# A change to a kernel

A Trainium2 kernel in raw Bass. Each change is traced through the code before it is run; then its result is given, and at the end why.

## The inputs

From the reference program:

~~~python
kernel_name = 'mk_early_fusion_d2_tok_img256_r4_63069a'
~~~

The reference program's inputs, by name, type and shape:

~~~text
x: float32 [8, 64, 64, 64]
txt: float32 [8, 128, 64]
L0_tok_Wq: float32 [64, 64]
L0_tok_bq: float32 [64]
L0_tok_Wk: float32 [64, 64]
L0_tok_bk: float32 [64]
L0_tok_Wv: float32 [64, 64]
L0_tok_bv: float32 [64]
L0_tok_Wo: float32 [64, 64]
L0_tok_bo: float32 [64]
L0_attn_Win: float32 [64, 64]
L0_attn_bin_: float32 [64]
L0_attn_Wout: float32 [64, 64]
L0_attn_bout: float32 [64]
L0_attn_A: float32 [4, 64, 64]
L0_attn_Bm: float32 [4, 64, 64]
L0_attn_Cm: float32 [4, 64, 64]
L0_attn_Dm: float32 [4, 64, 64]
L0_ffn_attention_mask: float32 [8, 1, 1, 1024]
L0_ffn_wr: float32 [64, 1]
L0_ffn_br: float32 [1]
L0_ffn_w1: float32 [64, 256]
L0_ffn_b1: float32 [256]
L0_ffn_w2: float32 [256, 64]
L0_ffn_b2: float32 [64]
L1_attn_Wq: float32 [64, 256]
L1_attn_Wk: float32 [64, 256]
L1_attn_Wv: float32 [64, 256]
L1_attn_Wo: float32 [256, 64]
L1_attn_bo: float32 [64]
L1_ffn_Wr: float32 [64, 64]
L1_ffn_br: float32 [64]
L1_ffn_W1: float32 [64, 64, 128]
L1_ffn_b1: float32 [64, 128]
L1_ffn_W2: float32 [64, 128, 64]
L1_ffn_b2: float32 [64, 64]
~~~

## The kernel

This version passes the check below. Parts that the changes do not touch are left out, as marked.

~~~python
import numpy as np
import concourse.bass as bass
from concourse import mybir
from contextlib import ExitStack
F32 = mybir.dt.float32
BF16 = mybir.dt.bfloat16
I32 = mybir.dt.int32
U32 = mybir.dt.uint32
ALU = mybir.AluOpType
ACT = mybir.ActivationFunctionType
AX = mybir.AxisListType
B, D, IMG = 8, 64, 64
GS, NH = 8, 8
WIN = (IMG // GS) ** 2
KWIN = GS * GS
TXT = 128
T = WIN + TXT
TOK = B * T
PAIRS = B // 2
CHUNKS = WIN // 2
CK = 16
L = T // CK
NPAIR = L // 2
SSM_LAYERS = 4
EPS = 1e-5
HID = 4 * D
CAP = T // 2 - 1
AH, AD = 8, 32
HALF = T // 2
TILES = TOK // HALF
UNIT = 4 * HALF
UNITS = 6 * B
E, EH = 64, 128
EW = EH + D
BLK = 64
NBLK = (2 * TOK + E * (BLK - 1)) // BLK // 8 * 8 + 8
GB = 8
GROUPS = NBLK // GB
SLOTS = NBLK * BLK
WTOK = [("ident", 128), ("tok_WqT", 128), ("tok_Wk", 128), ("tok_WvT", 128), ("tok_WoT", 128),
        ("tok_bq", 1), ("tok_bk", 1), ("tok_bv", 1), ("tok_bo", 1), ("headsel", 16), ("headsel8", 8), ("mean", 1)]
WA = [("A", 64), ("AT", 64), ("BB", 128), ("C", 64)]
WSSM = [("WinT", 128), ("bin", 64), ("WoutT", 128), ("bout", 64)] + [(f"DT{l}", 128) for l in range(SSM_LAYERS)]
WFFN = [("wr", 64), ("br", 1), ("w1", HID), ("b1", 2), ("w2", 128), ("b2", 64), ("sameb", 128), ("isck", CK)]
WEXP = [("Wo", 2 * D), ("bo", D), ("Wr", E), ("rbr", E)]
WMOE = [("b2", D), ("before_e", E), ("upto_e", E), ("iota_m", NBLK), ("steps", TOK // BLK), ("ones", 128)]
WBIT = [("before", 128), ("ones_b", 128), ("iota_e", E)]
def offsets(cols):
    at, out = 0, {}
    for name, n in cols:
        out[name] = (at, n)
        at += n
    return out, at
def build(nc, d, out, stage=9):
    with ExitStack() as ctx:
        def sb(name, shape, dt=F32):
            return ctx.enter_context(nc.sbuf_tensor(name, shape, dt))
        def sem(name):
            return ctx.enter_context(nc.semaphore(name))
        def packed(name, cols, parts=128):
            at, n = offsets(cols)
            t = sb("w_" + name, [parts, n])
            return t, (lambda key: t[:, at[key][0]:at[key][0] + at[key][1]])
        bank = [ctx.enter_context(nc.psum_tensor(f"bank{i}", [128, 512], F32)) for i in range(8)]
        img_tok = nc.dram_tensor("tokens_in", (B, T, D), F32, kind="Internal").ap()
        w_tok, wt = packed("tok", WTOK)
# ... lines 67 to 69 left out
        ident = wt("ident")
        def wa(key, l):
            at, n = offsets(WA)[0][key]
            return w_a[:, l, at:at + n]
        big = sb("big", [128, 3 * IMG * IMG])
        pixels = [big[:, IMG * IMG * u:IMG * IMG * (u + 1)] for u in range(3)]
        xw = [sb(f"windows{u}", [128, WIN, KWIN]) for u in range(2)]
        xT = [sb(f"xT{u}", [128, CHUNKS * 128]) for u in range(2)]
        q_mean = sb("q_mean", [128, PAIRS, WIN])
        heads = sb("heads", [128, 6 * 512])
        q_head = heads[:, 0:1024].rearrange("p (n j) -> p n j", j=16)
        qk_sb = heads[:, 1024:2048]
        qb_sb = sb("qb_sb", [128, 8])
        sT_sb = sb("sT_sb", [128, CHUNKS, 16])
        sc_sb = sb("sc_sb", [128, 8, 64])
# ... lines 85 to 88 left out
        cx_sb = heads[:, 2048:2560].rearrange("p (n h) -> p n h", h=8)
        vm_sb = heads[:, 2560:3072].rearrange("p (n h) -> p n h", h=8)
        ctx_sb = sb("ctx_sb", [128, WIN])
        hT_sb = sb("hT_sb", [128, WIN])
        hn_sb = sb("hn_sb", [64, PAIRS, 128])
        Z = sb("Z", [64, SSM_LAYERS, L, 65])
        pw = sb("pw", [64, 6, SSM_LAYERS, 2, 64])
        R = sb("R", [64, SSM_LAYERS, 4, L])
        KZ = sb("KZ", [128, SSM_LAYERS, 2 * L])
        WS = sb("WS", [128, SSM_LAYERS, NPAIR, 64])
# ... lines 99 to 124 left out
        XS = sb("XS", [64, 4, B, CK])
        x2 = over(0, [128, L, D])
        G = over(0, [128, 2, 2, NPAIR * 128])
# ... lines 128 to 141 left out
        QT = over(3, [128, 2, 2, T])
        KT = over(3, [128, 2, 2, 4, T])
        V = over(4, [HALF, 2, 2, AH, AD + 1])
        S = over(5, [HALF, 3, UNIT])
        S_max = over(1, [HALF, 3, 4])
        PT = over(4, [HALF, 2, UNIT])
# ... lines 148 to 153 left out
        x_slots = nc.dram_tensor("x_slots", (SLOTS, D), F32, kind="Internal").ap()
        y_slots = nc.dram_tensor("y_slots", (SLOTS, D), F32, kind="Internal").ap()
# ... lines 156 to 169 left out
        OH = over(4, [128, 3, L, E], BF16)
# ... lines 171 to 176 left out
        end = sb("end", [64, 1])
# ... lines 178 to 181 left out
        def wb(key):
            at, n = offsets(WBIT)[0][key]
            return w_bit[:, at:at + n]
        def we(key):
            at, n = offsets(WEXP)[0][key]
            return w_exp[:, at:at + n]
        s = {n: sem(n) for n in """wssm_in txt_in consts_set dve_own cbar_ps pow_ps pow_ready z_ps z_ready mt_ps mt_ready r_ps r_ready
            xw_ready q_ready qp_ps qhead_ready qk_ps qk_ready qb_ready xT_ps xT_ready sT_ps sT_ready sc_ps centered
            exped probs pT_ps pT_ready cx_ps cx_ready v_ps ctx_ready o_ps hT_ready hn_ps hn_ready ln_centered
            ln_squared ln_var ln_rstd u_ready uT_ps uTa_ready uTb_ready lin_ps f_ps x_copied xs_ready c_ps y_ready
            gelu_ready hLb_ready wout_ps h_ready ff1_ps ff1_ready ff2_ps wexp_ready wall_ps wall_ready x3_ready xN_ps
# ... lines 193 to 202 left out
        xs = [sem(f"pixels{p}_in") for p in range(PAIRS)]
        LATE = 16 * (6 if stage >= 5 else 4)
        LEVELS = [(2, 1, 1), (4, 2, 2), (8, 4, 4), (12, 8, 4), (24, 12, 12), (48, 24, 24)]
        AT = {m: i for i, (m, _, _) in enumerate(LEVELS)}
        WROW = 2 * L
        def nat(m, l):
            return wa("A", l) if m == 1 else pw[:, AT[m], l, 0, :]
        def tra(m, l):
            return wa("AT", l) if m == 1 else pw[:, AT[m], l, 1, :]
        def flat(t):
            return t[:, :, :].rearrange("p i h -> p (i h)")
        def half_bank(t, k):
            return t[:, 0:8, :] if k == 0 else t[:, 8:L, :]
        def bank_tokens(k, two):
            n = 8 if k == 0 else L - 8
            return bank[two + k][:, 0:64 * n].rearrange("p (i h) -> p i h", h=D)
        def mt_bank(l):
            return 1 + 2 * (l % 3)
        def rows(k):
            return 8 if k == 0 else L - 8
        def unit_shape(n):
            return (4, HALF) if n % 3 == 0 else (2, T)
        def unit_of(n):
            slot = n % 6
            return 4 * (slot // 3) + (0, 0, 2)[slot % 3], int(slot % 3 > 0)
        def tokens_of(k):
            return xN[:, :, :, 4 * k:4 * k + 4].rearrange("p b k i -> p (b k) i")
        block = ctx.enter_context(nc.Block())
        @block.sync
        def _(sp):
            sp.dma_start(w_tok[:, :], d["w_tok"]).then_inc(s["first_in"], 16)
            sp.dma_start(w_a[:, :, :], d["w_a"]).then_inc(s["first_in"], 16)
            for p in range(PAIRS):
                if p >= 3:
                    sp.wait_ge(s["xw_ready"], 8 * (p - 2))
                sp.dma_start(pixels[p % 3][:, :], d["x"][2 * p:2 * p + 2].rearrange("b c w h -> (b c) (w h)"))\
                    .then_inc(xs[p], 16)
            sp.dma_start(img_tok[:, WIN:T, :], d["txt"]).then_inc(s["txt_in"], 16)
            sp.dma_start(w_ssm[:, :], d["w_ssm"]).then_inc(s["wssm_in"], 16)
            sp.dma_start(w_ffn[:, :], d["w_ffn"]).then_inc(s["ffn_in"], 16)
            sp.dma_start(earlier[:, :, :], d["earlier"]).then_inc(s["ffn_in"], 16)
            for p in range(PAIRS):
                sp.wait_ge(s["hn_ready"], p + 1)
                sp.dma_start(img_tok[2 * p:2 * p + 2, 0:WIN, :].rearrange("b n c -> n b c"),
                             hn_sb[:, p, :].rearrange("n (b c) -> n b c", b=2)).then_inc(s["res_out"], 16)
            sp.wait_ge(s["res_out"], 16 * PAIRS)
            sp.wait_ge(s["txt_in"], 16)
            sp.dma_start(flat(hL), img_tok.rearrange("b (k i) h -> (b k) (i h)", i=L)).then_inc(s["res_in"], 16)
            if stage >= 4:
# ... lines 252 to 293 left out
            if stage <= 3:
                sp.wait_ge(s["h2_ready"] if stage == 3 else s["h_ready"] if stage == 2 else s["res_in"], 1 if stage > 1 else 16)
                sp.dma_start(out.rearrange("b (k i) h -> (b k) (i h)", i=L), flat(hL)).then_inc(s["out_done"], 16)
                sp.wait_ge(s["out_done"], 16)
        @block.gpsimd
        def _(pool):
            pool.memset(zero[:, :], 0.0).then_inc(s["zero_set"], 1)
            pool.memset(pT_sb[:, :, :, :], 0.0).then_inc(s["consts_set"], 1)
            pool.memset(KZ[:, :, :], 0.0).then_inc(s["consts_set"], 1)
            pool.memset(XS[:, :, :, :], 0.0).then_inc(s["consts_set"], 1)
            pool.memset(mhalf[:, :], -0.5).then_inc(s["consts_set"], 1)
            for p in range(PAIRS):
                pool.wait_ge(xs[p], 16)
                if p >= 2:
                    pool.wait_ge(s["sT_ps"], p - 1)
                    pool.wait_ge(s["q_ready"], p - 1)
                for gw in range(8):
                    pool.tensor_copy(xw[p % 2][:, 8 * gw:8 * gw + 8, :].rearrange("p gh (r s) -> p gh r s", r=GS),
                                     pixels[p % 3][:, 512 * gw:512 * gw + 512].rearrange("p (r gh s) -> p gh r s", r=GS, gh=8))\
                        .then_inc(s["xw_ready"], 1)
            pool.wait_ge(s["consts_set"], 4)
            if stage < 2:
                return
            def inv_std(n):
                pool.wait_ge(s["ln_var"], n + 1)
                pool.tensor_tensor(rstd[:, :], ln_v[:, :], mhalf[:, 0:L], ALU.pow).then_inc(s["ln_rstd"], 1)
            inv_std(0)
            pool.wait_ge(s["ln_centered"], 1)
            pool.wait_ge(s["wssm_in"], 16)
            pool.tensor_tensor(flat(hL).rearrange("p (i h) -> p i h", h=D), hL[:, :, :],
                               ws("bout").unsqueeze(1).broadcast_to([128, L, D]), ALU.add).then_inc(s["hLb_ready"], 1)
            for n in range(1, 6):
                inv_std(n)
            if stage < 3:
                return
            inv_std(6)
            pool.wait_ge(s["x2_ready"], 1)
            pool.tensor_tensor(hs[:, :, :], hL[:, :, :], x2[:, :, :], ALU.add).then_inc(s["hx_ready"], 1)
            if stage < 4:
                return
            inv_std(7)
            pool.memset(KT[:, :, :, :, :], 0.0).then_inc(s["ones_set"], 1)
            pool.memset(V[:, :, :, :, AD:AD + 1], 1.0).then_inc(s["ones_set"], 1)
            pool.wait_ge(s["res_in"], 32)
            pool.wait_ge(s["late_in"], LATE)
            pool.tensor_tensor(hN[:, :, :], hN[:, :, :], we("bo")[0:HALF, :].unsqueeze(1).broadcast_to([HALF, TILES, D]),
                               ALU.add).then_inc(s["hb_ready"], 1)
            if stage < 5:
                return
            inv_std(8)
            pool.wait_ge(s["h3_ready"], B)
            pool.wait_ge(s["ln_rstd"], 9)
            pool.memset(xT_sb[64:65, :, :], 1.0).then_inc(s["moe_consts"], 1)
            pool.wait_ge(s["slots_zeroed"], 16)
            pool.wait_ge(s["addr_ready"], 1)
            for k in range(2):
                for i in range(L):
                    pool.indirect_dma_start(x_slots, bass.IndirectOffsetOnAxis(addr[:, k, i:i + 1], 0), x4[:, i, :], None)\
                        .then_inc(scattered[(12 * k + i) // 4], 16)
            pool.wait_ge(s["y_stored"], 1)
            for i in range(L):
                for k in range(2):
                    pool.indirect_dma_start(y_back[:, k, i, :], None, y_slots, bass.IndirectOffsetOnAxis(addr[:, k, i:i + 1], 0))\
                        .then_inc(gathered[i // 2], 16)
        @block.scalar
        def _(act):
            copy = nc.scalar.copy
            for n in range(len(LEVELS)):
                act.wait_ge(s["pow_ps"], n + 1)
                copy(pw[:, n, :, :, :].rearrange("p l a n -> p (l a n)"), bank[0][0:64, :]).then_inc(s["pow_ready"], 1)
            def x_blocks(p):
                for g in range(CHUNKS // 4):
                    act.wait_ge(s["xT_ps"], 8 * p + g + 1)
                    if p >= 2:
                        act.wait_ge(s["cx_ps"], p - 1)
                    copy(xT[p % 2][:, 512 * g:512 * g + 512], bank[g % 2][:, :]).then_inc(s["xT_ready"], 1)
            x_blocks(0)
            for p in range(PAIRS):
                act.wait_ge(s["qk_ps"], p + 1)
                if p:
                    act.wait_ge(s["sT_ps"], p)
                copy(qk_sb[:, 0:512], bank[4][:, :])
                copy(qk_sb[:, 512:1024], bank[5][:, :]).then_inc(s["qk_ready"], 1)
                if p + 1 < PAIRS:
                    x_blocks(p + 1)
                act.wait_ge(s["centered"], p + 1)
                nc.scalar.activation(pr_sb[:, :, :], sc_sb[:, :, :], ACT.Exp, scale=float(D // NH) ** -0.5)\
                    .then_inc(s["exped"], 1)
                act.wait_ge(s["cx_ps"], p + 1)
                if p:
                    act.wait_ge(s["v_ps"], p)
                for b in range(2):
                    for k in range(2):
                        last = copy(cx_sb[64 * b:64 * b + 64, 32 * k:32 * k + 32, :],
                                    bank[2 + k][64 * b:64 * b + 64, :].rearrange("p (n b h) -> p n b h", b=2, h=8)[:, :, b, :])
                last.then_inc(s["cx_ready"], 1)
                act.wait_ge(s["hn_ps"], p + 1)
                copy(hn_sb[:, p, :], bank[6][0:64, 256:384]).then_inc(s["hn_ready"], 1)
            if stage < 2:
                return
            def squares(n, src):
                act.wait_ge(s["ln_centered"], n + 1)
                nc.scalar.activation(sq[:, :, :], src, ACT.Square).then_inc(s["ln_squared"], 1)
            def u_blocks(r):
                act.wait_ge(s["uT_ps"], r + 1)
                copy(uT[:, 0:512], bank[0][:, :]).then_inc(s["uTa_ready"], 1)
# ... lines 400 to 428 left out
            def query(b):
                act.wait_ge(s["QKV_ps"], 3 * b + 1)
                nc.scalar.activation(QT[:, b % 2, :, :].rearrange("p m t -> p (m t)"), bank[0][:, 0:2 * T], ACT.Copy,
                                     scale=float(AD) ** -0.5).then_inc(s["Q_ready"], 1)
# ... lines 433 to 485 left out
        def _(dve):
            done = [0]
            def link(ins):
                done[0] += 1
                ins.then_inc(s["dve_own"], 1)
                dve.wait_ge(s["dve_own"], done[0])
# ... lines 492 to 494 left out
            for l in range(SSM_LAYERS):
                copy(Z[:, l, 0, 0:64], ident[0:64, 0:64])
            dve.wait_ge(s["cbar_ps"], 1)
            copy(Z[:, :, 0, 64], bank[7][0:64, 0:SSM_LAYERS]).then_inc(s["z_ready"], 1)
            for n, m in enumerate((1, 2, 4, 8)):
                k = min(m, L - m)
                dve.wait_ge(s["z_ps"], n + 1)
                for l in range(SSM_LAYERS):
                    ins = copy(Z[:, l, m:m + k, :], bank[1 + l][0:64, 0:65 * k].rearrange("p (j n) -> p j n", n=65))
                ins.then_inc(s["z_ready"], 1)
            dve.wait_ge(s["z_ready"], 5)
            copy(R[:, :, 0, :], Z[:, :, :, 64]).then_inc(s["r_ready"], 1)
            def mt_copies(l):
                dve.wait_ge(s["mt_ps"], l + 1)
                k = mt_bank(l)
                for half in range(2):
                    q = slice(64 * half, 64 * half + 64)
                    odd = 1 - half
                    copy(WS[q, l, 0:4, :], bank[k][q, :].rearrange("p (j a n) -> p j a n", a=2, n=64)[:, :, odd, :])
                    copy(WS[q, l, 4:6, :], bank[k + 1][q, 0:256].rearrange("p (j a n) -> p j a n", a=2, n=64)[:, :, odd, :])
                    ins = copy(KZ[q, l, L + half:2 * L - 1 + half], bank[k + 1][q, 256:256 + L - 1])
                ins.then_inc(s["mt_ready"], 1)
            dve.wait_ge(s["consts_set"], 4)
            for l in range(SSM_LAYERS):
                mt_copies(l)
            for k in range(1, 4):
                dve.wait_ge(s["r_ps"], k)
                copy(R[:, :, k, :], bank[7][0:64, 0:SSM_LAYERS * L].rearrange("p (l j) -> p l j", j=L)).then_inc(s["r_ready"], 1)
            def means(p):
                for gw in range(8):
                    dve.wait_ge(s["xw_ready"], 8 * p + gw + 1)
                    ins = red(q_mean[:, p, :].rearrange("p (g w c) -> p g c w", g=4, w=2)[:, gw // 2, 4 * (gw % 2):4 * (gw % 2) + 4, :],
                              xw[p % 2][:, 8 * gw:8 * gw + 8, :].rearrange("p (c w) k -> p c w k", w=2), AX.X, ALU.add)
                link(ins)
                ts(q_mean[:, p, :], q_mean[:, p, :], 1.0 / KWIN, None, ALU.mult).then_inc(s["q_ready"], 1)
            means(0)
            for p in range(PAIRS):
                dve.wait_ge(s["qp_ps"], p + 1)
                nc.vector.scalar_tensor_tensor(
                    q_head[:, :, :], bank[6][:, 0:WIN].unsqueeze(2).broadcast_to([128, WIN, 16]), wt("tok_bq"),
                    wt("headsel").unsqueeze(1).broadcast_to([128, WIN, 16]), ALU.add, ALU.mult).then_inc(s["qhead_ready"], 1)
                dve.wait_ge(s["qk_ps"], p + 1)
                copy(qb_sb[:, :], bank[6][:, 64:72]).then_inc(s["qb_ready"], 1)
                dve.wait_ge(s["sT_ps"], p + 1)
                for w in range(2):
                    for k in range(2):
                        ins = copy(sT_sb[64 * w:64 * w + 64, 16 * k:16 * k + 16, :],
                                   bank[2 + k][64 * w:64 * w + 64, :].rearrange("p (c w j) -> p c w j", w=2, j=16)[:, :, w, :])
                ins.then_inc(s["sT_ready"], 1)
                dve.wait_ge(s["sc_ps"], p + 1)
                dve.wait_ge(s["qb_ready"], p + 1)
                link(tt(sc_sb[:, :, :], bank[5][:, :].rearrange("p (g k) -> p g k", k=64),
                        qb_sb[:, :].unsqueeze(2).broadcast_to([128, 8, 64]), ALU.add))
                link(red(mx_sb[:, :], sc_sb[:, :, :], AX.X, ALU.max))
                tt(sc_sb[:, :, :], sc_sb[:, :, :], mx_sb[:, :].unsqueeze(2).broadcast_to([128, 8, 64]), ALU.subtract)\
                    .then_inc(s["centered"], 1)
                dve.wait_ge(s["exped"], p + 1)
                link(red(sm_sb[:, :], pr_sb[:, :, :], AX.X, ALU.add))
                link(nc.vector.reciprocal(sm_sb[:, :], sm_sb[:, :]))
                tt(pr_sb[:, :, :], pr_sb[:, :, :], sm_sb[:, :].unsqueeze(2).broadcast_to([128, 8, 64]), ALU.mult)\
                    .then_inc(s["probs"], 1)
                dve.wait_ge(s["pT_ps"], p + 1)
                if p:
                    dve.wait_ge(s["cx_ps"], p)
                for w in range(2):
                    ins = copy(pT_sb[64 * w:64 * w + 64, :, w, :],
                               bank[7][64 * w:64 * w + 64, :].rearrange("p (c j) -> p c j", j=16))
                ins.then_inc(s["pT_ready"], 1)
                if p + 1 < PAIRS:
                    means(p + 1)
                dve.wait_ge(s["v_ps"], p + 1)
                link(tt(vm_sb[:, :, :], bank[4][:, :].rearrange("p (n h) -> p n h", h=8),
                        wt("headsel8").unsqueeze(1).broadcast_to([128, WIN, 8]), ALU.mult))
                link(red(ctx_sb[:, :], vm_sb[:, :, :], AX.X, ALU.add))
                ts(ctx_sb[:, :], ctx_sb[:, :], wt("tok_bv"), None, ALU.add).then_inc(s["ctx_ready"], 1)
                dve.wait_ge(s["o_ps"], p + 1)
                link(ts(ctx_sb[:, :], bank[6][:, 128:192], wt("tok_bo"), None, ALU.add))
                order = "p (g c w) -> p g c w"
                tt(hT_sb[:, :].rearrange(order, g=4, w=2), ctx_sb[:, :].rearrange(order, g=4, w=2),
                   q_mean[:, p, :].rearrange("p (g w c) -> p g c w", g=4, w=2), ALU.add).then_inc(s["hT_ready"], 1)
            if stage < 2:
                return
            def norm(n, src, dst, then):
                link(red(ln_s[:, :], src, AX.X, ALU.add))
                link(ts(ln_m[:, :], ln_s[:, :], 1.0 / D, None, ALU.mult))
                tt(xc[:, :, :], src, ln_m[:, :].unsqueeze(2).broadcast_to([128, L, D]), ALU.subtract)\
                    .then_inc(s["ln_centered"], 1)
                dve.wait_ge(s["ln_squared"], n + 1)
                link(red(ln_q[:, :], sq[:, :, :], AX.X, ALU.add))
                ts(ln_v[:, :], ln_q[:, :], 1.0 / D, EPS, ALU.mult, ALU.add).then_inc(s["ln_var"], 1)
                dve.wait_ge(s["ln_rstd"], n + 1)
                dve.wait_ge(s["ln_centered"], n + 1)
                tt(dst, xc[:, :, :], rstd[:, :].unsqueeze(2).broadcast_to([128, L, D]), ALU.mult).then_inc(s[then], 1)
            def u_blocks(r):
                dve.wait_ge(s["uT_ps"], r + 1)
                copy(uT[:, 512:768], bank[1][:, 0:256]).then_inc(s["uTb_ready"], 1)
# ... lines 591 to 664 left out
            def value(b):
                dve.wait_ge(s["QKV_ps"], 3 * b + 3)
                copy(V[:, b % 2, :, :, 0:AD], bank[0][0:HALF, :].rearrange("p (a h d) -> p a h d", a=2, h=AH))\
                    .then_inc(s["V_ready"], 1)
# ... lines 669 to 792 left out
        def _(pe):
            def mm(out, lhsT, rhs, start=True, stop=True, **kw):
                return nc.tensor.matmul(out, lhsT, rhs, start=start, stop=stop, **kw)
            def transpose(out, in_, n):
                return nc.tensor.transpose(out, in_, ident[0:n, 0:n])
# ... lines 798 to 801 left out
            def level(n):
                m, a, b = LEVELS[n]
                if n:
                    pe.wait_ge(s["pow_ready"], n)
                for l in range(SSM_LAYERS):
                    mm(bank[0][0:64, 128 * l:128 * l + 64], tra(a, l), nat(b, l))
                    ins = mm(bank[0][0:64, 128 * l + 64:128 * l + 128], nat(b, l), tra(a, l))
                ins.then_inc(s["pow_ps"], 1)
            def extend(n):
                m = 1 << n
                k = min(m, L - m)
                pe.wait_ge(s["z_ready"], n + 1)
                for l in range(SSM_LAYERS):
                    ins = mm(bank[1 + l][0:64, 0:65 * k], nat(m, l), Z[:, l, 0:k, :])
                ins.then_inc(s["z_ps"], 1)
            for n in range(4):
                level(n)
                extend(n)
            level(4)
            pe.wait_ge(s["z_ready"], 5)
            for l in range(SSM_LAYERS):
                if l == 3:
                    pe.wait_ge(s["mt_ready"], 1)
                k = mt_bank(l)
                mm(bank[k][:, :], wa("BB", l), Z[:, l, 0:8, 0:64])
                mm(bank[k + 1][:, 0:256], wa("BB", l), Z[:, l, 8:12, 0:64])
                mm(bank[k + 1][:, 256:256 + L - 1], wa("BB", l), Z[:, l, 0:L - 1, 64]).then_inc(s["mt_ps"], 1)
            level(5)
            pe.wait_ge(s["pow_ready"], 6)
            for k in range(1, 4):
                pe.wait_ge(s["r_ready"], k)
                for l in range(SSM_LAYERS):
                    ins = mm(bank[7][0:64, L * l:L * l + L], nat(48, l), R[:, l, k - 1, :])
                ins.then_inc(s["r_ps"], 1)
            def chunk(p, c):
                return xw[p % 2][:, 2 * c:2 * c + 2, :].rearrange("p n k -> p (n k)")
            def x_blocks(p):
                for g in range(CHUNKS // 4):
                    pe.wait_ge(s["xw_ready"], 8 * p + g + 1)
                    n = 8 * p + g
                    if n >= 2:
                        pe.wait_ge(s["xT_ready"], n - 1)
                    for k in range(4):
                        ins = transpose(bank[g % 2][:, 128 * k:128 * k + 128], chunk(p, 4 * g + k), 128)
                    ins.then_inc(s["xT_ps"], 1)
            x_blocks(0)
            for p in range(PAIRS):
                pe.wait_ge(s["q_ready"], p + 1)
                if p:
                    pe.wait_ge(s["hn_ready"], p)
                    pe.wait_ge(s["hT_ready"], p)
                mm(bank[6][:, 0:WIN], wt("tok_WqT"), q_mean[:, p, :]).then_inc(s["qp_ps"], 1)
                pe.wait_ge(s["qhead_ready"], p + 1)
                if p:
                    pe.wait_ge(s["centered"], p)
                    pe.wait_ge(s["ctx_ready"], p)
                qh = q_head[:, :, :].rearrange("p n j -> p (n j)")
                mm(bank[4][:, :], wt("tok_Wk"), qh[:, 0:512])
                mm(bank[5][:, :], wt("tok_Wk"), qh[:, 512:1024])
                for g in range(4):
                    for w in range(2):
                        ins = mm(bank[6][:, 64 + 2 * g + w:65 + 2 * g + w], qh[:, 128 * (2 * g + w):128 * (2 * g + w) + 128],
                                 wt("tok_bk"))
                ins.then_inc(s["qk_ps"], 1)
                pe.wait_ge(s["qk_ready"], p + 1)
                if p:
                    pe.wait_ge(s["cx_ready"], p)
                for c in range(CHUNKS):
                    ins = mm(bank[2 + c // 16][:, 32 * (c % 16):32 * (c % 16) + 32], chunk(p, c),
                             qk_sb[:, :].rearrange("p (g w c j) -> p g c w j", g=4, w=2, c=8)[:, c // 8, c % 8])
                ins.then_inc(s["sT_ps"], 1)
                pe.wait_ge(s["sT_ready"], p + 1)
                for g in range(4):
                    ins = transpose(bank[5][:, 128 * g:128 * g + 128],
                                    sT_sb[:, 8 * g:8 * g + 8, :].rearrange("p c j -> p (c j)"), 128)
                ins.then_inc(s["sc_ps"], 1)
                if p + 1 < PAIRS:
                    x_blocks(p + 1)
                pe.wait_ge(s["probs"], p + 1)
                for g in range(4):
                    ins = transpose(bank[7][:, 128 * g:128 * g + 128],
                                    pr_sb[:, 2 * g:2 * g + 2, :].rearrange("p w k -> p (w k)"), 128)
                ins.then_inc(s["pT_ps"], 1)
                pe.wait_ge(s["pT_ready"], p + 1)
                pe.wait_ge(s["xT_ready"], 8 * (p + 1))
                for c in range(CHUNKS):
                    ins = mm(bank[2 + c // 16][:, 32 * (c % 16):32 * (c % 16) + 32],
                             xT[p % 2][:, 128 * c:128 * c + 128], pT_sb[:, c, :, :].rearrange("p w j -> p (w j)"))
                ins.then_inc(s["cx_ps"], 1)
                pe.wait_ge(s["cx_ready"], p + 1)
                mm(bank[4][:, :], wt("tok_WvT"), cx_sb[:, :, :].rearrange("p n h -> p (n h)")).then_inc(s["v_ps"], 1)
                pe.wait_ge(s["ctx_ready"], p + 1)
                mm(bank[6][:, 128:192], wt("tok_WoT"), ctx_sb[:, :]).then_inc(s["o_ps"], 1)
                pe.wait_ge(s["hT_ready"], p + 1)
                transpose(bank[6][0:64, 256:384], hT_sb[:, :], 128).then_inc(s["hn_ps"], 1)
            if stage < 2:
                return
            def u_blocks(r, src):
                for j in range(NPAIR):
                    ins = transpose(bank[j // 4][:, 128 * (j % 4):128 * (j % 4) + 128],
                                    src[:, 2 * j:2 * j + 2, :].rearrange("p i h -> p (i h)"), 128)
                ins.then_inc(s["uT_ps"], 1)
            def u(j):
                return uT[:, 128 * j:128 * j + 128]
            def project(w):
                for j in range(NPAIR):
                    ins = mm(bank[2 + j // 4][:, 128 * (j % 4):128 * (j % 4) + 128], u(j), w)
                return ins
# ... lines 910 to 912 left out
            pe.wait_ge(s["uTb_ready"], 1)
            pe.wait_ge(s["wssm_in"], 16)
            project(ws("WinT")).then_inc(s["lin_ps"], 1)
            pe.wait_ge(s["u_ready"], 2)
            u_blocks(1, hs)
            pe.wait_ge(s["mt_ready"], 4)
            pe.wait_ge(s["r_ready"], 4)
            for l in range(SSM_LAYERS):
                pe.wait_ge(s["uTa_ready"], l + 2)
                pe.wait_ge(s["uTb_ready"], l + 2)
# ... lines 923 to 984 left out
            def tokens(b):
                return xN[:, b, :, :].rearrange("p k i -> p (k i)")
# ... lines 987 to 1062 left out
            def blocks64(src, then):
                for i in range(L):
                    ins = transpose(bank[i // 4][0:64, 128 * (i % 4):128 * (i % 4) + 128], src[:, i, :], 128)
                ins.then_inc(s[then], 1)
# ... lines 1067 to 1118 left out
DEBUG_STAGE = 9
def _pack(cols, parts, values):
    out = np.zeros((parts, sum(n for _, n in cols)), np.float32)
    at = 0
# ... lines 1123 to 1127 left out
def _diag2(m):
    out = np.zeros((128, 128), np.float32)
    out[:64, :64] = m
    out[64:, 64:] = m
    return out
def _twice(v):
    return np.concatenate([v, v], axis=0)
def _row(v, parts=128):
    return np.broadcast_to(np.reshape(v, (1, -1)), (parts, v.size))
# ... lines 1137 to 1184 left out
def kernel(**inputs):
# ... lines 1186 to 1191 left out
    for name, v in feeds.items():
        v = np.ascontiguousarray(v)
        arrays[f"in_{name}"] = v
        args[name] = nc.dram_tensor(f"in_{name}", v.shape, mybir.dt.from_np(v.dtype), kind="ExternalInput").ap()
    out = nc.dram_tensor("out_0", (B, T, D), F32, kind="ExternalOutput").ap()
# ... lines 1197 to 1200 left out
~~~

## The check

Each version is built for the chip and then run in the instruction-level simulator with its race detector on. The run must end, and the outputs must be finite and agree with the reference within bounds. A version can fail by a data race, a semaphore race, a deadlock, NaN or inf, wrong values, a read of memory that it has not written, or a refusal by the build. The simulator fills memory that was never written with NaN and refuses most reads of bytes that still belong to an earlier tile.

## Change 1, to the kernel above

~~~diff
--- before.py
+++ after.py
@@ -17,6 +17,7 @@
 T = WIN + TXT
 TOK = B * T
 PAIRS = B // 2
+POOL_ROWS = 5
 CHUNKS = WIN // 2
 CK = 16
 L = T // CK
@@ -75,6 +76,7 @@
         pixels = [big[:, IMG * IMG * u:IMG * IMG * (u + 1)] for u in range(3)]
         xw = [sb(f"windows{u}", [128, WIN, KWIN]) for u in range(2)]
         xT = [sb(f"xT{u}", [128, CHUNKS * 128]) for u in range(2)]
+        q_sum = sb("q_sum", [128, WIN])
         q_mean = sb("q_mean", [128, PAIRS, WIN])
         heads = sb("heads", [128, 6 * 512])
         q_head = heads[:, 0:1024].rearrange("p (n j) -> p n j", j=16)
@@ -185,8 +187,8 @@
         def we(key):
             at, n = offsets(WEXP)[0][key]
             return w_exp[:, at:at + n]
-        s = {n: sem(n) for n in """wssm_in txt_in consts_set dve_own cbar_ps pow_ps pow_ready z_ps z_ready mt_ps mt_ready r_ps r_ready
-            xw_ready q_ready qp_ps qhead_ready qk_ps qk_ready qb_ready xT_ps xT_ready sT_ps sT_ready sc_ps centered
+        s = {n: sem(n) for n in """wssm_in txt_in consts_set dve_own cbar_ps pow_ps pow_ready z_ps z_ready mt_ps mt_ready r_ready
+            xw_pool_ready xw_act_ready q_ready qp_ps qhead_ready qk_ps qk_ready qb_ready xT_ps xT_ready sT_ps sT_ready sc_ps centered
             exped probs pT_ps pT_ready cx_ps cx_ready v_ps ctx_ready o_ps hT_ready hn_ps hn_ready ln_centered
             ln_squared ln_var ln_rstd u_ready uT_ps uTa_ready uTb_ready lin_ps f_ps x_copied xs_ready c_ps y_ready
             gelu_ready hLb_ready wout_ps h_ready ff1_ps ff1_ready ff2_ps wexp_ready wall_ps wall_ready x3_ready xN_ps
@@ -216,8 +218,9 @@
         def bank_tokens(k, two):
             n = 8 if k == 0 else L - 8
             return bank[two + k][:, 0:64 * n].rearrange("p (i h) -> p i h", h=D)
-        def mt_bank(l):
-            return 1 + 2 * (l % 3)
+        def sort_row(copy, p, gw):
+            return copy(xw[p % 2][:, 8 * gw:8 * gw + 8, :].rearrange("p gh (r s) -> p gh r s", r=GS),
+                        pixels[p % 3][:, 512 * gw:512 * gw + 512].rearrange("p (r gh s) -> p gh r s", r=GS, gh=8))
         def rows(k):
             return 8 if k == 0 else L - 8
         def unit_shape(n):
@@ -234,7 +237,9 @@
             sp.dma_start(w_a[:, :, :], d["w_a"]).then_inc(s["first_in"], 16)
             for p in range(PAIRS):
                 if p >= 3:
-                    sp.wait_ge(s["xw_ready"], 8 * (p - 2))
+                    sp.wait_ge(s["xw_pool_ready"], POOL_ROWS * (p - 2))
+                    sp.wait_ge(s["xw_act_ready"], (8 - POOL_ROWS) * (p - 2))
+                    sp.wait_ge(s["q_ready"], p - 2)
                 sp.dma_start(pixels[p % 3][:, :], d["x"][2 * p:2 * p + 2].rearrange("b c w h -> (b c) (w h)"))\
                     .then_inc(xs[p], 16)
             sp.dma_start(img_tok[:, WIN:T, :], d["txt"]).then_inc(s["txt_in"], 16)
@@ -306,11 +311,9 @@
                 pool.wait_ge(xs[p], 16)
                 if p >= 2:
                     pool.wait_ge(s["sT_ps"], p - 1)
-                    pool.wait_ge(s["q_ready"], p - 1)
-                for gw in range(8):
-                    pool.tensor_copy(xw[p % 2][:, 8 * gw:8 * gw + 8, :].rearrange("p gh (r s) -> p gh r s", r=GS),
-                                     pixels[p % 3][:, 512 * gw:512 * gw + 512].rearrange("p (r gh s) -> p gh r s", r=GS, gh=8))\
-                        .then_inc(s["xw_ready"], 1)
+                    pool.wait_ge(s["xT_ps"], 8 * (p - 1))
+                for gw in range(POOL_ROWS):
+                    sort_row(pool.tensor_copy, p, gw).then_inc(s["xw_pool_ready"], 1)
             pool.wait_ge(s["consts_set"], 4)
             if stage < 2:
                 return
@@ -358,37 +361,67 @@
         @block.scalar
         def _(act):
             copy = nc.scalar.copy
-            for n in range(len(LEVELS)):
+            def powers(n):
                 act.wait_ge(s["pow_ps"], n + 1)
                 copy(pw[:, n, :, :, :].rearrange("p l a n -> p (l a n)"), bank[0][0:64, :]).then_inc(s["pow_ready"], 1)
-            def x_blocks(p):
-                for g in range(CHUNKS // 4):
+            def sort(p):
+                act.wait_ge(xs[p], 16)
+                if p >= 2:
+                    act.wait_ge(s["sT_ps"], p - 1)
+                    act.wait_ge(s["xT_ps"], 8 * (p - 1))
+                for gw in range(POOL_ROWS, 8):
+                    sort_row(copy, p, gw).then_inc(s["xw_act_ready"], 1)
+            def x_blocks(p, blocks):
+                if p >= 2:
+                    act.wait_ge(s["cx_ps"], p - 1)
+                for g in blocks:
                     act.wait_ge(s["xT_ps"], 8 * p + g + 1)
-                    if p >= 2:
-                        act.wait_ge(s["cx_ps"], p - 1)
                     copy(xT[p % 2][:, 512 * g:512 * g + 512], bank[g % 2][:, :]).then_inc(s["xT_ready"], 1)
-            x_blocks(0)
-            for p in range(PAIRS):
+            def keyed_queries(p):
                 act.wait_ge(s["qk_ps"], p + 1)
                 if p:
                     act.wait_ge(s["sT_ps"], p)
                 copy(qk_sb[:, 0:512], bank[4][:, :])
                 copy(qk_sb[:, 512:1024], bank[5][:, :]).then_inc(s["qk_ready"], 1)
-                if p + 1 < PAIRS:
-                    x_blocks(p + 1)
+            def exponentials(p):
                 act.wait_ge(s["centered"], p + 1)
                 nc.scalar.activation(pr_sb[:, :, :], sc_sb[:, :, :], ACT.Exp, scale=float(D // NH) ** -0.5)\
                     .then_inc(s["exped"], 1)
+            def weighted_pixels(p):
                 act.wait_ge(s["cx_ps"], p + 1)
                 if p:
                     act.wait_ge(s["v_ps"], p)
                 for b in range(2):
                     for k in range(2):
                         last = copy(cx_sb[64 * b:64 * b + 64, 32 * k:32 * k + 32, :],
-                                    bank[2 + k][64 * b:64 * b + 64, :].rearrange("p (n b h) -> p n b h", b=2, h=8)[:, :, b, :])
+                                    bank[4 + k][64 * b:64 * b + 64, :].rearrange("p (n b h) -> p n b h", b=2, h=8)[:, :, b, :])
                 last.then_inc(s["cx_ready"], 1)
+            def tokens_out(p):
                 act.wait_ge(s["hn_ps"], p + 1)
-                copy(hn_sb[:, p, :], bank[6][0:64, 256:384]).then_inc(s["hn_ready"], 1)
+                copy(hn_sb[:, p, :], bank[7][0:64, 256:384]).then_inc(s["hn_ready"], 1)
+            for n in range(4):
+                powers(n)
+            sort(0)
+            powers(4)
+            powers(5)
+            x_blocks(0, range(4))
+            keyed_queries(0)
+            sort(1)
+            x_blocks(0, range(4, 8))
+            exponentials(0)
+            for p in range(PAIRS):
+                if p + 1 < PAIRS:
+                    x_blocks(p + 1, range(4))
+                    keyed_queries(p + 1)
+                if p + 2 < PAIRS:
+                    sort(p + 2)
+                weighted_pixels(p)
+                if p:
+                    tokens_out(p - 1)
+                if p + 1 < PAIRS:
+                    x_blocks(p + 1, range(4, 8))
+                    exponentials(p + 1)
+            tokens_out(PAIRS - 1)
             if stage < 2:
                 return
             def squares(n, src):
@@ -504,55 +537,58 @@
                 ins.then_inc(s["z_ready"], 1)
             dve.wait_ge(s["z_ready"], 5)
             copy(R[:, :, 0, :], Z[:, :, :, 64]).then_inc(s["r_ready"], 1)
-            def mt_copies(l):
+            dve.wait_ge(s["consts_set"], 4)
+            def scan_matrices(l):
                 dve.wait_ge(s["mt_ps"], l + 1)
-                k = mt_bank(l)
                 for half in range(2):
                     q = slice(64 * half, 64 * half + 64)
                     odd = 1 - half
-                    copy(WS[q, l, 0:4, :], bank[k][q, :].rearrange("p (j a n) -> p j a n", a=2, n=64)[:, :, odd, :])
-                    copy(WS[q, l, 4:6, :], bank[k + 1][q, 0:256].rearrange("p (j a n) -> p j a n", a=2, n=64)[:, :, odd, :])
-                    ins = copy(KZ[q, l, L + half:2 * L - 1 + half], bank[k + 1][q, 256:256 + L - 1])
-                ins.then_inc(s["mt_ready"], 1)
-            dve.wait_ge(s["consts_set"], 4)
-            for l in range(SSM_LAYERS):
-                mt_copies(l)
-            for k in range(1, 4):
-                dve.wait_ge(s["r_ps"], k)
-                copy(R[:, :, k, :], bank[7][0:64, 0:SSM_LAYERS * L].rearrange("p (l j) -> p l j", j=L)).then_inc(s["r_ready"], 1)
-            def means(p):
-                for gw in range(8):
-                    dve.wait_ge(s["xw_ready"], 8 * p + gw + 1)
-                    ins = red(q_mean[:, p, :].rearrange("p (g w c) -> p g c w", g=4, w=2)[:, gw // 2, 4 * (gw % 2):4 * (gw % 2) + 4, :],
-                              xw[p % 2][:, 8 * gw:8 * gw + 8, :].rearrange("p (c w) k -> p c w k", w=2), AX.X, ALU.add)
+                    copy(WS[q, l, 0:4, :], bank[0][q, :].rearrange("p (j a n) -> p j a n", a=2, n=64)[:, :, odd, :])
+                    copy(WS[q, l, 4:6, :], bank[1][q, 0:256].rearrange("p (j a n) -> p j a n", a=2, n=64)[:, :, odd, :])
+                    ins = copy(KZ[q, l, L + half:2 * L - 1 + half], bank[1][q, 256:256 + L - 1])
+                if l:
+                    ins = copy(R[:, :, l, :], bank[1][0:64, 320:320 + SSM_LAYERS * L].rearrange("p (m j) -> p m j", j=L))
+                    ins.then_inc(s["r_ready"], 1)
+                else:
+                    ins.then_inc(s["mt_ready"], 1)
+            def means(p, rows):
+                dve.wait_ge(xs[p], 16)
+                for gw in rows:
+                    ins = red(q_sum[:, 8 * gw:8 * gw + 8],
+                              pixels[p % 3][:, 512 * gw:512 * gw + 512].rearrange("p (r gh s) -> p gh r s", r=GS, gh=8), AX.XY, ALU.add)
                 link(ins)
-                ts(q_mean[:, p, :], q_mean[:, p, :], 1.0 / KWIN, None, ALU.mult).then_inc(s["q_ready"], 1)
-            means(0)
-            for p in range(PAIRS):
+                if gw == 7:
+                    ts(q_mean[:, p, :].rearrange("p (g w c) -> p g c w", g=4, w=2), q_sum[:, :].rearrange("p (g c w) -> p g c w", g=4, w=2),
+                       1.0 / KWIN, None, ALU.mult).then_inc(s["q_ready"], 1)
+            def head_queries(p):
                 dve.wait_ge(s["qp_ps"], p + 1)
                 nc.vector.scalar_tensor_tensor(
                     q_head[:, :, :], bank[6][:, 0:WIN].unsqueeze(2).broadcast_to([128, WIN, 16]), wt("tok_bq"),
                     wt("headsel").unsqueeze(1).broadcast_to([128, WIN, 16]), ALU.add, ALU.mult).then_inc(s["qhead_ready"], 1)
                 dve.wait_ge(s["qk_ps"], p + 1)
                 copy(qb_sb[:, :], bank[6][:, 64:72]).then_inc(s["qb_ready"], 1)
+            def own_scores(p):
                 dve.wait_ge(s["sT_ps"], p + 1)
                 for w in range(2):
                     for k in range(2):
                         ins = copy(sT_sb[64 * w:64 * w + 64, 16 * k:16 * k + 16, :],
                                    bank[2 + k][64 * w:64 * w + 64, :].rearrange("p (c w j) -> p c w j", w=2, j=16)[:, :, w, :])
                 ins.then_inc(s["sT_ready"], 1)
+            def center(p):
                 dve.wait_ge(s["sc_ps"], p + 1)
                 dve.wait_ge(s["qb_ready"], p + 1)
-                link(tt(sc_sb[:, :, :], bank[5][:, :].rearrange("p (g k) -> p g k", k=64),
+                link(tt(sc_sb[:, :, :], bank[2][:, :].rearrange("p (g k) -> p g k", k=64),
                         qb_sb[:, :].unsqueeze(2).broadcast_to([128, 8, 64]), ALU.add))
                 link(red(mx_sb[:, :], sc_sb[:, :, :], AX.X, ALU.max))
                 tt(sc_sb[:, :, :], sc_sb[:, :, :], mx_sb[:, :].unsqueeze(2).broadcast_to([128, 8, 64]), ALU.subtract)\
                     .then_inc(s["centered"], 1)
+            def normalise(p):
                 dve.wait_ge(s["exped"], p + 1)
                 link(red(sm_sb[:, :], pr_sb[:, :, :], AX.X, ALU.add))
                 link(nc.vector.reciprocal(sm_sb[:, :], sm_sb[:, :]))
                 tt(pr_sb[:, :, :], pr_sb[:, :, :], sm_sb[:, :].unsqueeze(2).broadcast_to([128, 8, 64]), ALU.mult)\
                     .then_inc(s["probs"], 1)
+            def spread_probabilities(p):
                 dve.wait_ge(s["pT_ps"], p + 1)
                 if p:
                     dve.wait_ge(s["cx_ps"], p)
@@ -560,18 +596,45 @@
                     ins = copy(pT_sb[64 * w:64 * w + 64, :, w, :],
                                bank[7][64 * w:64 * w + 64, :].rearrange("p (c j) -> p c j", j=16))
                 ins.then_inc(s["pT_ready"], 1)
-                if p + 1 < PAIRS:
-                    means(p + 1)
+            def values(p):
                 dve.wait_ge(s["v_ps"], p + 1)
-                link(tt(vm_sb[:, :, :], bank[4][:, :].rearrange("p (n h) -> p n h", h=8),
+                link(tt(vm_sb[:, :, :], bank[3][:, :].rearrange("p (n h) -> p n h", h=8),
                         wt("headsel8").unsqueeze(1).broadcast_to([128, WIN, 8]), ALU.mult))
                 link(red(ctx_sb[:, :], vm_sb[:, :, :], AX.X, ALU.add))
                 ts(ctx_sb[:, :], ctx_sb[:, :], wt("tok_bv"), None, ALU.add).then_inc(s["ctx_ready"], 1)
+            def add_queries(p):
                 dve.wait_ge(s["o_ps"], p + 1)
-                link(ts(ctx_sb[:, :], bank[6][:, 128:192], wt("tok_bo"), None, ALU.add))
                 order = "p (g c w) -> p g c w"
-                tt(hT_sb[:, :].rearrange(order, g=4, w=2), ctx_sb[:, :].rearrange(order, g=4, w=2),
-                   q_mean[:, p, :].rearrange("p (g w c) -> p g c w", g=4, w=2), ALU.add).then_inc(s["hT_ready"], 1)
+                nc.vector.scalar_tensor_tensor(hT_sb[:, :].rearrange(order, g=4, w=2), bank[7][:, 128:192].rearrange(order, g=4, w=2), wt("tok_bo"),
+                                               q_mean[:, p, :].rearrange("p (g w c) -> p g c w", g=4, w=2), ALU.add, ALU.add)\
+                    .then_inc(s["hT_ready"], 1)
+            means(0, range(8))
+            head_queries(0)
+            means(1, range(4))
+            own_scores(0)
+            center(0)
+            means(1, range(4, 8))
+            normalise(0)
+            scan_matrices(0)
+            for p in range(PAIRS):
+                if p + 1 < PAIRS:
+                    head_queries(p + 1)
+                spread_probabilities(p)
+                if p + 1 < PAIRS:
+                    own_scores(p + 1)
+                if p:
+                    add_queries(p - 1)
+                if p + 1 < PAIRS:
+                    center(p + 1)
+                    if p + 2 < PAIRS:
+                        means(p + 2, range(4))
+                    normalise(p + 1)
+                values(p)
+                if p + 1 < PAIRS:
+                    if p + 2 < PAIRS:
+                        means(p + 2, range(4, 8))
+                    scan_matrices(p + 1)
+            add_queries(PAIRS - 1)
             if stage < 2:
                 return
             def norm(n, src, dst, then):
@@ -818,43 +881,43 @@
                 level(n)
                 extend(n)
             level(4)
-            pe.wait_ge(s["z_ready"], 5)
-            for l in range(SSM_LAYERS):
-                if l == 3:
-                    pe.wait_ge(s["mt_ready"], 1)
-                k = mt_bank(l)
-                mm(bank[k][:, :], wa("BB", l), Z[:, l, 0:8, 0:64])
-                mm(bank[k + 1][:, 0:256], wa("BB", l), Z[:, l, 8:12, 0:64])
-                mm(bank[k + 1][:, 256:256 + L - 1], wa("BB", l), Z[:, l, 0:L - 1, 64]).then_inc(s["mt_ps"], 1)
             level(5)
-            pe.wait_ge(s["pow_ready"], 6)
-            for k in range(1, 4):
-                pe.wait_ge(s["r_ready"], k)
-                for l in range(SSM_LAYERS):
-                    ins = mm(bank[7][0:64, L * l:L * l + L], nat(48, l), R[:, l, k - 1, :])
-                ins.then_inc(s["r_ps"], 1)
+            def scan_matrices(l):
+                pe.wait_ge(s["xT_ready"], 8 * (l + 1))
+                mm(bank[0][:, :], wa("BB", l), Z[:, l, 0:8, 0:64])
+                mm(bank[1][:, 0:256], wa("BB", l), Z[:, l, 8:12, 0:64])
+                ins = mm(bank[1][:, 256:256 + L - 1], wa("BB", l), Z[:, l, 0:L - 1, 64])
+                if l:
+                    pe.wait_ge(s["r_ready"], l)
+                    for m in range(SSM_LAYERS):
+                        ins = mm(bank[1][0:64, 320 + L * m:320 + L * m + L], nat(48, m), R[:, m, l - 1, :])
+                ins.then_inc(s["mt_ps"], 1)
             def chunk(p, c):
                 return xw[p % 2][:, 2 * c:2 * c + 2, :].rearrange("p n k -> p (n k)")
-            def x_blocks(p):
-                for g in range(CHUNKS // 4):
-                    pe.wait_ge(s["xw_ready"], 8 * p + g + 1)
+            def x_blocks(p, blocks):
+                for g in blocks:
+                    if g < POOL_ROWS:
+                        pe.wait_ge(s["xw_pool_ready"], POOL_ROWS * p + g + 1)
+                    else:
+                        pe.wait_ge(s["xw_act_ready"], (8 - POOL_ROWS) * p + g - POOL_ROWS + 1)
                     n = 8 * p + g
                     if n >= 2:
                         pe.wait_ge(s["xT_ready"], n - 1)
+                    if p and g == 0:
+                        pe.wait_ge(s["r_ready"], p)
+                        pe.wait_ge(s["mt_ready"], 1)
                     for k in range(4):
                         ins = transpose(bank[g % 2][:, 128 * k:128 * k + 128], chunk(p, 4 * g + k), 128)
                     ins.then_inc(s["xT_ps"], 1)
-            x_blocks(0)
-            for p in range(PAIRS):
+            def project_queries(p):
                 pe.wait_ge(s["q_ready"], p + 1)
                 if p:
-                    pe.wait_ge(s["hn_ready"], p)
-                    pe.wait_ge(s["hT_ready"], p)
+                    pe.wait_ge(s["qb_ready"], p)
                 mm(bank[6][:, 0:WIN], wt("tok_WqT"), q_mean[:, p, :]).then_inc(s["qp_ps"], 1)
+            def keyed_queries(p):
                 pe.wait_ge(s["qhead_ready"], p + 1)
-                if p:
-                    pe.wait_ge(s["centered"], p)
-                    pe.wait_ge(s["ctx_ready"], p)
+                if p >= 2:
+                    pe.wait_ge(s["cx_ready"], p - 1)
                 qh = q_head[:, :, :].rearrange("p n j -> p (n j)")
                 mm(bank[4][:, :], wt("tok_Wk"), qh[:, 0:512])
                 mm(bank[5][:, :], wt("tok_Wk"), qh[:, 512:1024])
@@ -863,37 +926,77 @@
                         ins = mm(bank[6][:, 64 + 2 * g + w:65 + 2 * g + w], qh[:, 128 * (2 * g + w):128 * (2 * g + w) + 128],
                                  wt("tok_bk"))
                 ins.then_inc(s["qk_ps"], 1)
+            def scores(p):
                 pe.wait_ge(s["qk_ready"], p + 1)
                 if p:
-                    pe.wait_ge(s["cx_ready"], p)
+                    pe.wait_ge(s["centered"], p)
+                if p >= 2:
+                    pe.wait_ge(s["ctx_ready"], p - 1)
                 for c in range(CHUNKS):
                     ins = mm(bank[2 + c // 16][:, 32 * (c % 16):32 * (c % 16) + 32], chunk(p, c),
                              qk_sb[:, :].rearrange("p (g w c j) -> p g c w j", g=4, w=2, c=8)[:, c // 8, c % 8])
                 ins.then_inc(s["sT_ps"], 1)
+            def turn_scores(p):
                 pe.wait_ge(s["sT_ready"], p + 1)
                 for g in range(4):
-                    ins = transpose(bank[5][:, 128 * g:128 * g + 128],
+                    ins = transpose(bank[2][:, 128 * g:128 * g + 128],
                                     sT_sb[:, 8 * g:8 * g + 8, :].rearrange("p c j -> p (c j)"), 128)
                 ins.then_inc(s["sc_ps"], 1)
-                if p + 1 < PAIRS:
-                    x_blocks(p + 1)
+            def turn_probabilities(p):
                 pe.wait_ge(s["probs"], p + 1)
+                if p >= 2:
+                    pe.wait_ge(s["hn_ready"], p - 1)
                 for g in range(4):
                     ins = transpose(bank[7][:, 128 * g:128 * g + 128],
                                     pr_sb[:, 2 * g:2 * g + 2, :].rearrange("p w k -> p (w k)"), 128)
                 ins.then_inc(s["pT_ps"], 1)
+            def weighted_pixels(p):
                 pe.wait_ge(s["pT_ready"], p + 1)
                 pe.wait_ge(s["xT_ready"], 8 * (p + 1))
                 for c in range(CHUNKS):
-                    ins = mm(bank[2 + c // 16][:, 32 * (c % 16):32 * (c % 16) + 32],
+                    ins = mm(bank[4 + c // 16][:, 32 * (c % 16):32 * (c % 16) + 32],
                              xT[p % 2][:, 128 * c:128 * c + 128], pT_sb[:, c, :, :].rearrange("p w j -> p (w j)"))
                 ins.then_inc(s["cx_ps"], 1)
+            def project_values(p):
                 pe.wait_ge(s["cx_ready"], p + 1)
-                mm(bank[4][:, :], wt("tok_WvT"), cx_sb[:, :, :].rearrange("p n h -> p (n h)")).then_inc(s["v_ps"], 1)
+                mm(bank[3][:, :], wt("tok_WvT"), cx_sb[:, :, :].rearrange("p n h -> p (n h)")).then_inc(s["v_ps"], 1)
+            def project_out(p):
+                pe.wait_ge(s["pT_ready"], min(p + 2, PAIRS))
                 pe.wait_ge(s["ctx_ready"], p + 1)
-                mm(bank[6][:, 128:192], wt("tok_WoT"), ctx_sb[:, :]).then_inc(s["o_ps"], 1)
+                mm(bank[7][:, 128:192], wt("tok_WoT"), ctx_sb[:, :]).then_inc(s["o_ps"], 1)
+            def turn_tokens(p):
                 pe.wait_ge(s["hT_ready"], p + 1)
-                transpose(bank[6][0:64, 256:384], hT_sb[:, :], 128).then_inc(s["hn_ps"], 1)
+                transpose(bank[7][0:64, 256:384], hT_sb[:, :], 128).then_inc(s["hn_ps"], 1)
+            pe.wait_ge(s["pow_ready"], 6)
+            pe.wait_ge(s["z_ready"], 5)
+            x_blocks(0, range(4))
+            project_queries(0)
+            keyed_queries(0)
+            x_blocks(0, range(4, 8))
+            scores(0)
+            turn_scores(0)
+            scan_matrices(0)
+            for p in range(PAIRS):
+                if p + 1 < PAIRS:
+                    project_queries(p + 1)
+                    x_blocks(p + 1, range(4))
+                    keyed_queries(p + 1)
+                turn_probabilities(p)
+                if p + 1 < PAIRS:
+                    scores(p + 1)
+                if p:
+                    project_out(p - 1)
+                weighted_pixels(p)
+                if p:
+                    turn_tokens(p - 1)
+                if p + 1 < PAIRS:
+                    turn_scores(p + 1)
+                    x_blocks(p + 1, range(4, 8))
+                project_values(p)
+                if p + 1 < PAIRS:
+                    scan_matrices(p + 1)
+            project_out(PAIRS - 1)
+            turn_tokens(PAIRS - 1)
             if stage < 2:
                 return
             def u_blocks(r, src):
@@ -915,8 +1018,7 @@
             project(ws("WinT")).then_inc(s["lin_ps"], 1)
             pe.wait_ge(s["u_ready"], 2)
             u_blocks(1, hs)
-            pe.wait_ge(s["mt_ready"], 4)
-            pe.wait_ge(s["r_ready"], 4)
+            pe.wait_ge(s["r_ready"], SSM_LAYERS)
             for l in range(SSM_LAYERS):
                 pe.wait_ge(s["uTa_ready"], l + 2)
                 pe.wait_ge(s["uTb_ready"], l + 2)
~~~

### Trace

1. The diff in order.
 - Constants: `POOL_ROWS = 5`; SBUF `q_sum` [128, 64].
 - Semaphores: `xw_ready` becomes `xw_pool_ready` and `xw_act_ready`; `r_ps` goes; `mt_bank` becomes `sort_row`.
 - sync: waits before the pixels 3 load.
 - gpsimd: sorts rows 0 to 4, with an `xT_ps` wait in place of `q_ready`.
 - scalar: sorts rows 5 to 7; functions reordered; `cx` read from banks 4 and 5, tokens from bank 7.
 - vector: `means` reads `pixels` into `q_sum`; scan matrices read banks 0 and 1, with R in bank 1; scores in bank 2, values in bank 3, output in bank 7; one fused `add_queries`.
 - tensor: the matching banks and software-pipelined order; the tail waits only for `r_ready`.

2. Are the new operands legal? `q_sum` adds 256 B per partition, a small growth. The output of `add_queries` is SBUF, with a single PSUM tensor input (bank 7), `q_mean` in SBUF and a [128,1] pointer scalar. One PSUM tensor input is within the VectorE limit. `AX.XY` reduces r and s, the last two of four dims, leaving gh for 8 outputs. The R matmuls use columns 320 to 367 of bank 1, beside 256 to 266: disjoint and inside 512.

3. Do the first trips deadlock? PE: `pow_ready` 6 and `z_ready` 5, then `x_blocks(0, range(4))`. ACT runs powers 0 to 3, sort(0), powers 4 and 5, then the copies, so `pow_ready` reaches 6. PE g=2 waits `xT_ready` 1 and g=3 waits 2; ACT supplies them. PE g=5 waits `xw_act_ready` 1, supplied by sort(0). PE g=6 waits `xT_ready` 5, which needs ACT past `keyed_queries(0)` and sort(1); `qk_ps` 1 was already issued. `scan_matrices(0)` waits `xT_ready` 8, also supplied. No cycle appears.

4. Loop trip p=0. PE `project_queries(1)` needs `q_ready` 2, given by means(1) before normalise(0). `x_blocks(1)` g=0 needs `r_ready` 1 and `mt_ready` 1, given by the early R copy and DVE scan(0). `keyed_queries(1)` needs `qhead_ready` 2, from DVE `head_queries(1)`. ACT sort(2) needs `sT_ps` 1 and `xT_ps` 8. PE g=6 of pair 1 needs `xT_ready` 13; ACT gets there after `weighted_pixels(0)`, whose `cx_ps` 1 PE issued before. DVE center(1) needs `sc_ps` 2, and normalise(1) needs `exped` 2 after ACT blocks 4 to 7. This trip closes.

5. Middle and last trips. p=1: project_out(0) waits `pT_ready` 2 and `ctx_ready` 1; spread(1) and values(0) give them. DVE own(2) waits `sT_ps` 3, issued before project_out(0). turn_tokens(0) gets `hT_ready` 1 from add_queries(0), then ACT gives `hn_ready` 1 for turn_probabilities(2). p=3: no next pair; project_out(2) waits `pT_ready` 4, from spread(3), whose `pT_ps` 4 comes first. The tail uses `ctx_ready` 4. It runs to the end.

6. Are the shared banks guarded? Banks 4 and 5: weighted pixels follow `qk_ready` p+2 (waited in scores(p+1)), and keyed queries of p>=2 wait `cx_ready` p-1. Bank 2: turn_scores waits `sT_ready`; the next scores wait `centered`. Bank 3: project_values follows turn_scores(p+1), hence `sT_ready`; scores(p>=2) wait `ctx_ready` p-1. Bank 7: turn_probabilities waits `hn_ready` p-1, and project_out waits for the spread copy. Banks 0 and 1: `xT_ready` 8(l+1) precedes scan writes, and `r_ready` p precedes the next g=0. Bank 6: `qb_ready` p covers both readers. The rearrangement holds here.

7. Is `pixels` reused safely? pixels 3 reuses slot 0 after `xw_pool_ready` 5, `xw_act_ready` 3 and `q_ready` 1: pool, ACT and DVE readers of pair 0 are all covered. `q_sum` is rewritten only after a DVE wait for `qp_ps`, which PE raises after waiting for the `q_ready` that the scaling raised.
 Is `xw` overwritten too early? Pair 2 waits `sT_ps` 1 and `xT_ps` 8, covering both PE readers on pool and on ACT.

8. Is `xw` completely written before each reader? The removed `means` had waited all eight `xw_ready` values, so `q_ready` used to imply the whole sort. In place of the sort, `means` now waits only for `xs[p]`.
 For pair 0, `x_blocks(0, range(4, 8))` precedes scores(0): g=4 waits `xw_pool_ready` 5, and g=5 to 7 wait `xw_act_ready` 1 to 3. Covered.
 For pair 1 the order is `x_blocks(p + 1, range(4))`, `keyed_queries(p + 1)`, `turn_probabilities(p)`, `scores(p + 1)`; the range(4, 8) blocks come after. g=3 waits `xw_pool_ready` 5+3+1 = 9. Yet scores(1) runs `for c in range(CHUNKS)`, so chunks 0 to 31, all eight rows.

9. Rows 5 to 7 of pair 1: scores(1) waits `qk_ready` 2, raised by an ACT copy queued after sort(1). The Trainium skill's tensor and PSUM pages call ACT's queue strict FIFO, and the kernel relies on this elsewhere: two `qk_sb` copies share one increment. Those rows are taken as covered.

10. Row 4 of pair 1: pool writes `xw[1][:, 32:40, :]` and raises `xw_pool_ready` from 9 to 10. Chunks 16 to 19 are windows 32 to 39, exactly these bytes. Does another wait imply the value 10?
 - PE before scores(1): `first_in` 32, `pow_ready` 6, `z_ready` 5, `q_ready` 2, `qb_ready` 1, `xw_pool_ready` at most 9, `xw_act_ready` 3, `xT_ready` at most 10, `r_ready` 1, `mt_ready` 1, `qhead_ready` 2, `sT_ready` 1, `probs` 1, `qk_ready` 2, `centered` 1.
 - ACT up to `qk_ready` 2: `xs[1]`, `xT_ps` 12, `qk_ps` 2, `sT_ps` 1, `centered` 1. None comes from pool row 4.
 - DVE: `consts_set` 4 (pool memsets before the sort), `xs[1]`, and PE or ACT results. None.
 - sync: its only `xw_pool_ready` wait is 5, for pair 0.
 So no path orders the pool write of row 4 before the matmul on chunk 16.

11. Later pairs: scores(2) has seen at most 14, not 15; scores(3) at most 19, not 20. The same gap occurs three times in all. By timing the pool copy may well have finished first, leaving values correct, but a race detector that works from ordering still finds the pair of accesses. A late copy would instead let stale or unwritten bytes be read.

12. Weighing: operands, banks and waits in the rest close, and no deadlock was found. The fault met first is the unordered GpSimd write of row 4 of `xw[1]` against the TensorE read in scores(1). The forecast is a data race; the remaining doubt is whether the detector reports a pair that timing keeps apart.

Verdict before the run: it fails with a data race (chance of passing: 7 in 100).

### Result

The version was refused by the build.

~~~text
AssertionError: scalar_tensor_tensor: in1 lowers to [[256, 128], [16, 4], [1, 8], [8, 2]], which has 3 free dimensions of more than one element; the compiler back end takes at most two besides the partition dimension (contiguous dimensions merge: slice or rearrange the operand so that they do, or issue one scalar_tensor_tensor per outer index) (the compiler back end: "ScalarTensorTensor instruction requires 2D or 3D inputs")
  line 1299, in kernel: build(nc, args, out, DEBUG_STAGE)
  line 518, in build: @block.vector
  line 626, in _: add_queries(p - 1)
  line 608, in add_queries: nc.vector.scalar_tensor_tensor(hT_sb[:, :].rearrange(order, g=4, w=2), bank[7][:, 128:192].rearrange(order, g=4, w=2), wt("tok_bo"),
~~~

## Trying a fix

The message says that `in1` of the `scalar_tensor_tensor` in `add_queries` has three free dimensions, where the back end takes two. `in1` is `q_mean` read as g, c, w with steps 16, 1, 8 and counts 4, 8, 2, so nothing merges. The change fused the former `ts` and `tt` into this instruction; step 2 checked its memories, not its dimensions. A repair that keeps the fusion must bring the operand down to two free dimensions. One instruction per g leaves c and w, keeps the fusion, and puts the increment on the last. `head_queries` uses the same instruction with only two free dimensions. The refusal also stopped the build before the fault of steps 10 and 11 could show: `scores(p + 1)` reads row 4 without a wait for it, for pairs 1 to 3. A wait for `POOL_ROWS * (p + 1)` inside `scores` mends it.

~~~diff
--- before.py
+++ after.py
@@ -605,8 +605,10 @@
             def add_queries(p):
                 dve.wait_ge(s["o_ps"], p + 1)
-                order = "p (g c w) -> p g c w"
-                nc.vector.scalar_tensor_tensor(hT_sb[:, :].rearrange(order, g=4, w=2), bank[7][:, 128:192].rearrange(order, g=4, w=2), wt("tok_bo"),
-                                               q_mean[:, p, :].rearrange("p (g w c) -> p g c w", g=4, w=2), ALU.add, ALU.add)\
-                    .then_inc(s["hT_ready"], 1)
+                for g in range(4):
+                    ins = nc.vector.scalar_tensor_tensor(
+                        hT_sb[:, 16 * g:16 * g + 16].rearrange("p (c w) -> p c w", w=2),
+                        bank[7][:, 128 + 16 * g:144 + 16 * g].rearrange("p (c w) -> p c w", w=2), wt("tok_bo"),
+                        q_mean[:, p, 16 * g:16 * g + 16].rearrange("p (w c) -> p c w", w=2), ALU.add, ALU.add)
+                ins.then_inc(s["hT_ready"], 1)
             means(0, range(8))
             head_queries(0)
@@ -928,4 +930,5 @@
                 ins.then_inc(s["qk_ps"], 1)
             def scores(p):
+                pe.wait_ge(s["xw_pool_ready"], POOL_ROWS * (p + 1))
                 pe.wait_ge(s["qk_ready"], p + 1)
                 if p:
~~~

Each slice has free counts 8 and 2, and the four cover all 64 windows once, so the refusal should go. One `hT_ready` increment per pair remains, on the last instruction of one queue. The new wait asks for 5, 10, 15 and 20; the pool sort for each pair depends only on earlier tensor work, so no cycle appears. The remaining risk is another fault in the reordered schedule or in lines left out, which the refusal hid. Chance of passing: 85 in 100.

The patched version failed with a data race.

~~~text
PsumBankConflict: PSUM bank conflict (core 0): PE WRITE(bank7) and the earlier Activation READ(bank7) both use PSUM bank 7, partitions 0-31, and nothing orders them: the earlier instruction is Activation instruction #81 and engine PE is only synchronized with Activation instructions through #80. Two engines may not access one 2048-byte PSUM bank within the same 32-partition quadrant at the same time, reads included and whether or not their bytes overlap (here partitions 0-63 on Activation and 0-127 on PE): the bank is one single-ported RAM per partition and the hardware does not arbitrate. On trn2 the NEFF runs to completion and NRT reports TRAINIUM_NC_ERROR_TYPE_PSUM_COLLISION (NRT_EXEC_COMPLETED_WITH_ERR, code 1004), a colliding read can return corrupted data and a colliding Activation or DVE write is mostly dropped; measured for every pairing of a PE write, an Activation read or write and a DVE read or write in one block, clean across quadrants and across banks. Order the two with a semaphore wait, or put them on different banks. (neuron-cc's scheduler fences such pairs, in a pass
~~~

### A second try, on top of the first

The first try closed the refusal; the fault it hid now shows. PE writes bank 7 on partitions 0-127 while an Activation read on partitions 0-63 is unordered. That read is `tokens_out(2)`. In the last trip the scalar engine runs `weighted_pixels(3)`, then `tokens_out(2)`. The tensor engine then issues `project_out(3)` after `pT_ready` 4 and `ctx_ready` 4. The latter traces back only to `cx_ready` 4, raised by the copy just before, which fits #80 against #81. Earlier trips are covered: `turn_probabilities(p + 1)` waits for `hn_ready` p before `project_out(p)`. After the loop no such call follows, and the change had moved the tokens to bank 7. The repair can supply `hn_ready` 3. A wait for p inside `project_out`, at its bank 7 write, serves every pair.

~~~diff
--- before.py
+++ after.py
@@ -965,4 +965,6 @@
                 mm(bank[3][:, :], wt("tok_WvT"), cx_sb[:, :, :].rearrange("p n h -> p (n h)")).then_inc(s["v_ps"], 1)
             def project_out(p):
+                if p:
+                    pe.wait_ge(s["hn_ready"], p)
                 pe.wait_ge(s["pT_ready"], min(p + 2, PAIRS))
                 pe.wait_ge(s["ctx_ready"], p + 1)
~~~

`project_out(3)` now follows `tokens_out(2)`, which itself needs only `turn_tokens(2)`, issued before it, so no deadlock follows. For pairs 1 and 2 the count was already waited for. The other reader, `add_queries(2)`, precedes `ctx_ready` 4, and later stages likely follow the token stores, which wait for `hn_ready` 4. Recounting banks 0 to 6 shows no second gap. What remains is left-out code and the stages behind it. Chance of passing: 88 in 100.

The patched version passed the check.

The run confirms both the refusal's cure and the bank 7 order; it was not run on a chip. The patch keeps the fusion as four instructions per pair and gives up the overlap of `project_out(3)` with `tokens_out(2)`. No run tested the row 4 wait alone. "depends only on earlier tensor work" is false: `pool.wait_ge(xs[p], 16)` also waits for loads. "likely" guessed at left-out lines.

## Why change 1 failed

Neighbouring dimensions of more than one element merge only when the outer step equals the inner step times its count: here 1 is not 8·2, and 16 is not 1·8. The limit comes from the message. Before the change, a `tt` took this permuted view.

Bank 7 has its own rule. By the Trainium skill's PSUM page, a TensorE write and a ScalarE read may not meet in one bank and quadrant, even on disjoint columns. Before the change, the tokens lay in bank 6, guarded by `hn_ready`.

On a chip. The build refuses this version, so no program exists and nothing reaches a chip.

The trace in hindsight. Step 2 went wrong. It asked whether the operands of `add_queries` are legal, but checked only memory spaces and the scalar. The diff shows a `tt` with the same permuted view becoming a `scalar_tensor_tensor`; that was the point at which to list its steps.

Step 6 is also false in saying that the banks are guarded. For bank 7 it names the `hn_ready` wait of `turn_probabilities` and the spread copy, but does not follow the drain after the loop, where no `turn_probabilities` stands between `turn_tokens(PAIRS - 2)` and `project_out(PAIRS - 1)`. The first try's run reported this gap, and the patched version closes it. Step 5 looked at that tail for deadlock only. Step 12 carries both errors on: it says that the other operands and banks close, and it names the row 4 race as the fault met first, where the refusal comes before it.

The row 4 race of steps 8 to 11 follows from the printed waits, but no run reported it: the build refused the first version, and the first try already carried the `xw_pool_ready` wait in `scores`.

To carry over. When a change introduces a `scalar_tensor_tensor`, by fusing instructions or otherwise, write out each operand's [step, count] pairs, merge the contiguous ones, and check that at most two free dimensions of more than one element remain, even if the same view was accepted by `tensor_tensor`. When a loop is software-pipelined, check the bank guards again for the calls after the loop, where a wait that another call supplied is missing.
